# A change to a kernel

A Trainium2 kernel in raw Bass. Each change is traced through the code before it is run; then its result is given, and at the end why.

## The inputs

From the reference program:

~~~python
kernel_name = 'mk_hybrid_d4_jaxref_r8_8521d3'
~~~

The reference program's inputs, by name, type and shape:

~~~text
L0_attn_a_X: float32 [8, 512, 128]
L0_attn_a_Wq: float32 [128, 128]
L0_attn_a_Wv: float32 [128, 128]
L0_attn_a_q_norm_w: float32 [16, 8]
L0_attn_a_v_norm_w: float32 [16, 8]
L0_attn_b_Wq: float32 [128, 128]
L0_attn_b_Wk: float32 [128, 128]
L0_attn_b_Wv: float32 [128, 128]
L0_ffn_gate_w: float32 [8, 128]
L0_ffn_expert_bias: float32 [8]
L0_ffn_w_up: float32 [8, 512, 128]
L0_ffn_w_down: float32 [8, 128, 512]
L1_attn_a_Wqkv: float32 [128, 384]
L1_attn_a_bqkv: float32 [384]
L1_attn_a_Wout: float32 [128, 128]
L1_attn_a_bout: float32 [128]
L1_attn_b_Wk: float32 [128, 128]
L1_attn_b_Wq: float32 [128, 128]
L1_attn_b_Wv: float32 [128, 128]
L1_ffn_Wg: float32 [128, 8]
L1_ffn_bg: float32 [8]
L1_ffn_W1: float32 [8, 128, 512]
L1_ffn_b1: float32 [8, 512]
L1_ffn_W2: float32 [8, 512, 128]
L1_ffn_b2: float32 [8, 128]
L2_attn_a_Wq: float32 [128, 128]
L2_attn_a_bq: float32 [128]
L2_attn_a_Wk: float32 [128, 128]
L2_attn_a_bk: float32 [128]
L2_attn_a_Wv: float32 [128, 128]
L2_attn_a_bv: float32 [128]
L2_attn_a_Wo: float32 [128, 128]
L2_attn_a_bo: float32 [128]
L2_attn_b_w_qkv: float32 [128, 384]
L2_attn_b_w_proj: float32 [128, 128]
L2_attn_b_b_proj: float32 [128]
L2_attn_b_ln_gamma: float32 [128]
L2_attn_b_ln_beta: float32 [128]
L2_ffn_w_gate: float32 [352, 128]
L2_ffn_w_up: float32 [352, 128]
L2_ffn_w_down: float32 [128, 352]
L3_attn_a_qkv_w: float32 [384, 128]
L3_attn_a_qkv_b: float32 [384]
L3_attn_a_proj_w: float32 [128, 128]
L3_attn_a_proj_b: float32 [128]
L3_attn_b_w_norm_in: float32 [128]
L3_attn_b_w_norm_out: float32 [128]
L3_attn_b_router_w1: float32 [128, 64]
L3_attn_b_router_w2: float32 [64, 3]
L3_attn_b_router_b2: float32 [3]
L3_attn_b_ttt_w1: float32 [128, 32]
L3_attn_b_ttt_b1: float32 [32]
L3_attn_b_ttt_w2: float32 [32, 32]
L3_attn_b_ttt_b2: float32 [32]
L3_attn_b_lambdas: float32 [8]
L3_attn_b_slr_wq1: float32 [128, 32]
L3_attn_b_slr_wq2: float32 [128, 32]
L3_attn_b_slr_wk1: float32 [128, 32]
L3_attn_b_slr_wk2: float32 [128, 32]
L3_attn_b_slr_wv: float32 [128, 32]
L3_attn_b_slr_wo: float32 [32, 128]
L3_attn_b_slr_lam: float32 []
L3_attn_b_landmarks: float32 [64, 128]
L3_attn_b_mix_w: float32 [256, 128]
L3_attn_b_bus_compress: float32 [128, 128]
L3_attn_b_bus_expand: float32 [128, 128]
L3_attn_b_bus_publish: float32 [128, 128]
L3_ffn_w_gate: float32 [352, 128]
L3_ffn_w_up: float32 [352, 128]
L3_ffn_w_down: float32 [128, 352]
~~~

## The kernel

This version passes the check below. Parts that the changes do not touch are left out, as marked.

~~~python
import math
from contextlib import ExitStack
import numpy as np
import concourse.bass as bass
from concourse import mybir
FP32 = mybir.dt.float32
BF16 = mybir.dt.bfloat16
I32 = mybir.dt.int32
U32 = mybir.dt.uint32
ALU = mybir.AluOpType
ACT = mybir.ActivationFunctionType
AX = mybir.AxisListType
B, S, D = 8, 512, 128
# ... lines 14 to 16 left out
H, HD = 16, 8
# ... lines 18 to 32 left out
class Signal:
    def __init__(self, sem):
        self.sem, self.base, self.per = sem, PRIME, 0
    def begin(self, per):
        self.per = per
# ... lines 38 to 41 left out
    def upto(self, n):
        return self.base + n
    def end(self, rounds):
        self.base += rounds * self.per
class Chain:
    def __init__(self, signal, eng, i, passed=None):
        self.s, self.eng, self.i, self.k, self.passed = signal, eng, i, 0, passed
    def link(self, ins):
        self.k += 1
        ins.then_inc(self.s.sem, 1)
        self.eng.wait_ge(self.s.sem, self.s.at(self.i, self.k))
        if self.passed is not None:
            self.eng.sem_inc(self.passed, 1)
    def close(self):
        assert self.k <= self.s.per, (self.k, self.s.per)
        if self.s.per > self.k:
            self.eng.sem_inc(self.s.sem, self.s.per - self.k)
class Core:
    def __init__(self, nc, ctx):
        self.nc, self.ctx = nc, ctx
# ... lines 62 to 65 left out
    def begin(self, **per):
        out = []
        for name, n in per.items():
            s = self.signals[name]
            s.begin(n)
            out.append(s)
        return out
# ... lines 73 to 75 left out
class Landed:
    def __init__(self, core, name):
        self.sem, self.count = core.ctx.enter_context(core.nc.semaphore(name)), 0
# ... lines 79 to 108 left out
def load_stage(core, dram):
    nc = core.nc
    core.pool_passed = core.ctx.enter_context(nc.semaphore("pool_passed"))
    core.w = {}
    core.X = core.sb("X", [P, NT, D])
    core.XN = core.sb("XN", [P, NT, D])
    core.XNT = core.sb("XNT", [P, NT * P])
    core.identf = core.sb("identf", [P, P])
    core.identb = core.sb("identb", [P, P], BF16)
    core.mask_qk = core.sb("mask_qk", [P, P], BF16)
    core.mask_kq = core.sb("mask_kq", [P, P], BF16)
    core.pair_q = core.sb("pair_q", [P, P], BF16)
    core.pair_k = core.sb("pair_k", [P, P], BF16)
    core.ones_rows = core.sb("ones_rows", [24, S], BF16)
    core.pick_rows = core.sb("pick_rows", [3 * 32, B, P], BF16)
    core.keep_kq = core.sb("keep_kq", [P, P])
    core.ones = core.sb("ones", [P, P])
    core.iota8 = core.sb("iota8", [P, 8])
    core.minus_half = core.sb("minus_half", [P, 8])
    core.grid_base = core.sb("grid_base", [P, 1])
    core.w_inT = core.sb("w_inT", [P, 2 * HID])
    core.w_outT = core.sb("w_outT", [P, 3, D])
    core.onesb = core.sb("onesb", [P, P], BF16)
    core.earlier = core.sb("earlier", [P, P], BF16)
    core.rank8 = core.sb("rank8", [P, 8])
    core.tri8 = core.sb("tri8", [P, 8, 8])
    core.iota_blocks = core.sb("iota_blocks", [P, ROUTED])
    core.zeros = core.sb("zeros", [P, D])
    core.rows_in = nc.dram_tensor("rows_in", [2 * ROUTED * P, D], FP32).ap()
    core.rows_out = nc.dram_tensor("rows_out", [2 * ROUTED * P, D], FP32).ap()
    core.cleared = Landed(core, "rows_cleared")
    core.clears = 4
    core.scattered = [Landed(core, f"scattered{h}") for h in range(2)]
    core.fetched = [Landed(core, f"fetched{k}") for k in range(3)]
    core.stored = [Landed(core, f"rows_stored{h}") for h in range(2)]
    core.gathered = [Landed(core, f"gathered{b}") for b in range(B)]
    core.room_up = core.sb("room_up", [P, 8, S])
    core.room_down = core.sb("room_down", [P, 8, TB, D])
    core.pieces_stored = [Landed(core, f"{n}_pieces_stored") for n in "qk"]
    core.stack_ready = [Landed(core, f"stack_ready{half}") for half in range(2)]
    core.max_placed = [Landed(core, f"max_placed{half}") for half in range(2)]
    core.ones_placed = Landed(core, "ones_placed")
    core.loads2 = core.ctx.enter_context(nc.semaphore("weights2_loaded"))
    core.work_base = None
    made = core.ctx.enter_context(nc.semaphore("constants_made"))
    done = core.ctx.enter_context(nc.semaphore("x_loaded"))
    core.loads = core.ctx.enter_context(nc.semaphore("weights_loaded"))
    core.dram, core.loads2_count = dram, 0
    dram_now = {name: src for name, src in dram.items() if name not in LATER}
    core.loads_pending = 16 * (len(dram_now) - 1)
# ... lines 159 to 161 left out
    with nc.Block() as block:
        @block.sync
        def _(sp):
            sp.dma_start(core.X[:, :, :], token_view(dram["X"])).then_inc(done, 16)
            for name, src in dram_now.items():
                if name != "X":
                    dst = core.w[name][tuple(slice(0, x) for x in src.shape)]
                    sp.dma_start(dst, src).then_inc(core.loads, 16)
            sp.wait_ge(done, 16)
        @block.vector
        def _(dve):
            for s in core.signals.values():
                dve.sem_inc(s.sem, PRIME)
        @block.gpsimd
        def _(pool):
# ... lines 177 to 212 left out
            pool.memset(core.grid_base[:, :], GRID_BASE).then_inc(made, 1)
# ... lines 214 to 228 left out
def store_stage(core, out):
    nc = core.nc
    stored = core.ctx.enter_context(nc.semaphore("stored"))
    with nc.Block() as block:
        @block.sync
        def _(sp):
            sp.dma_start(token_view(out), core.X[:, :, :]).then_inc(stored, 16)
            sp.wait_ge(stored, 16)
def norm_stage(core, name, turned=True):
    nc = core.nc
    with ExitStack() as ctx:
# ... lines 240 to 242 left out
        rstd = ctx.enter_context(nc.sbuf_tensor(f"{name}_rstd", [P, 2, TB], FP32))
        ps = ctx.enter_context(nc.psum_tensor(f"{name}_ps", [P, 4, S], FP32))
        sig = core.begin(dve_step=1, stats_ready=1, rstd_ready=1, norm_ready=1, pool_norm_ready=1, normT_in_psum=1,
                         normT_ready=1)
        dve_step, stats_ready, rstd_ready, norm_ready, pool_norm_ready, normT_in_psum, normT_ready = sig
        block = ctx.enter_context(nc.Block())
# ... lines 249 to 251 left out
            def _(sp):
                sp.wait_ge(core.loads, pending)
# ... lines 254 to 260 left out
        def _(dve):
            ch = Chain(dve_step, dve, 0)
            for b in range(B + 1):
                u = b % 2
                if b < B:
                    for t in range(TB):
                        st = dve.bn_stats(stats[:, u, t, :], core.X[:, b * TB + t, :])
                    ch.link(st)
                    if b >= 2:
                        dve.wait_ge(pool_norm_ready.sem, pool_norm_ready.upto(b - 1))
                    for t in range(TB):
                        ag = dve.bn_aggr(mv[:, u, t, :], stats[:, u, t, :])
                    ch.link(ag)
                    dve.tensor_scalar(var[:, u, :], mv[:, u, :, 1], LN_EPS, None, ALU.add).then_inc(stats_ready.sem, 1)
                if b > 0:
                    normalise(dve, b - 1, (0, 1)).then_inc(norm_ready.sem, 1)
            dve_step.per = ch.k
        @block.gpsimd
        def _(pool):
            for b in range(B):
                u = b % 2
                pool.wait_ge(stats_ready.sem, stats_ready.upto(b + 1))
                if b >= 2:
                    pool.wait_ge(norm_ready.sem, norm_ready.upto(b - 1))
                pool.tensor_tensor(rstd[:, u, :], var[:, u, :], core.minus_half[:, 0:TB], ALU.pow).then_inc(rstd_ready.sem, 1)
                normalise(pool, b, (2, 3)).then_inc(pool_norm_ready.sem, 1)
        if turned:
            @block.tensor
            def _(pe):
                for b in range(B):
                    if b >= 4:
                        pe.wait_ge(normT_ready.sem, normT_ready.upto(b - 3))
                    pe.wait_ge(norm_ready.sem, norm_ready.upto(b + 1))
                    for t in range(TB):
                        if t == 2:
                            pe.wait_ge(pool_norm_ready.sem, pool_norm_ready.upto(b + 1))
                        tr = pe.transpose(ps[:, b % 4, t * P:(t + 1) * P], core.XN[:, b * TB + t, :], core.identf[:, :])
                    tr.then_inc(normT_in_psum.sem, 1)
            @block.scalar
            def _(act):
                for b in range(B):
                    act.wait_ge(normT_in_psum.sem, normT_in_psum.upto(b + 1))
                    act.activation(core.XNT[:, b * S:(b + 1) * S], ps[:, b % 4, :], ACT.Copy).then_inc(normT_ready.sem, 1)
    for s in sig[1:5]:
        s.per = B
    for s in sig[5:]:
        s.per = B * turned
    core.end(1, sig)
class RowNorm:
    def __init__(self, core, sb, banks, passes=1):
        self.core, self.banks, self.passes = core, banks, passes
# ... lines 312 to 316 left out
        self.sig = core.begin(row_stats_ready=B, row_rstd_ready=B, row_bias_ready=B, row_norm_ready=B, rowT_in_psum=B, rowT_ready=B)
# ... lines 318 to 336 left out
    def normalise(self, act, b):
        act.wait_ge(self.bias_ready.sem, self.bias_ready.upto(b + 1))
        for n in range(b % B * TB, (b % B + 1) * TB):
            e = act.activation(self.core.XN[:, n, :], self.core.X[:, n, :], ACT.Identity, bias=self.shift[:, n:n + 1],
                               scale=self.rstd[:, n:n + 1])
        e.then_inc(self.norm_ready.sem, 1)
    def normalise_tile(self, act, b, t):
# ... lines 344 to 346 left out
        e = act.activation(self.core.XN[:, n, :], self.core.X[:, n, :], ACT.Identity, bias=self.shift[:, n:n + 1],
                           scale=self.rstd[:, n:n + 1])
# ... lines 349 to 371 left out
def heads_attention_stage(core, name, w, wo=None, bo=None, qk_bias=None, v_bias=None, rope=None, eps=0.0,
                          out_norm=None, grouped=False, carry=False):
    nc = core.nc
    scale = 1.0 if grouped else 1.0 / math.sqrt(HD)
# ... lines 376 to 384 left out
    ALL = B * STEPS
# ... lines 386 to 391 left out
    with ExitStack() as ctx:
# ... lines 393 to 433 left out
        sig = core.begin(spare_ready=1, spare_read=1, first_piece=1, q_pieces_ready=1, k_pieces_ready=1, scores_ready=1, scores_read=1,
# ... lines 435 to 442 left out
        if grouped:
            flat_stored = own.enter_context(nc.semaphore(f"{name}_flat_stored"))
            regrouped = [own.enter_context(nc.semaphore(f"{name}_{n}_regrouped")) for n in "qk"]
        block = ctx.enter_context(nc.Block())
# ... lines 447 to 516 left out
        def _(sp):
            def store_pieces(n, a):
                sp.wait_ge(pieces_ready[a].sem, pieces_ready[a].upto(n + 1))
                if n >= 1:
                    for half in range(2):
                        sp.wait_ge(stack_ready[half].sem, stack_ready[half].after(4 * n))
# ... lines 523 to 526 left out
            def place_stack(n, half):
                for a in range(2):
                    sp.wait_ge(pieces_stored[a].sem, pieces_stored[a].after(PLACES * (n + 1)))
                if n >= 2:
                    sp.wait_ge(scoresT_ready.sem, scoresT_ready.upto((n - 2) * STEPS + (2 * half + 2) * L))
                for a, dst in enumerate((qs[n % 2], ks[n % 2])):
                    for hh in range(2):
                        sp.dma_start(dst[64 * hh:64 * hh + STACK, 4 * half:4 * half + 4, :],
                                     stack[a, :, 2 * hh + half].rearrange("k d c s -> k d (c s)")).then_inc(stack_ready[half].sem, 16)
            def place_max(n):
                b, half = n // 2, n % 2
                sp.wait_ge(spare_read.sem, spare_read.upto(use["max", n] + 1))
                for hh in range(2):
                    sp.dma_start(qs[b % 2][64 * hh + M_ROW:64 * hh + M_ROW + 3, 4 * half:4 * half + 4, :],
                                 mT[12 * hh:12 * hh + 12, :]).then_inc(max_placed[half].sem, 16)
# ... lines 542 to 678 left out
        def _(act):
            def exponentials(T, b, g, l):
# ... lines 681 to 685 left out
                act.activation(probs(n % 3, c, 0)[:, 2 * p:2 * p + 2, :], ps_t[:, :, 0:width[c]],
                               ACT.Exp, scale=scale).then_inc(probs_ready.sem, 1)
# ... lines 688 to 817 left out
        def _(dve):
# ... lines 819 to 828 left out
            def split_maxima(n):
                b, half = n // 2, n % 2
                dve.wait_ge(scores_read.sem, scores_read.upto(b * STEPS + (2 * half + 2) * L))
# ... lines 832 to 851 left out
            def subtract_first(what, n):
# ... lines 853 to 856 left out
                dve.tensor_tensor(turn[a][1][:, :], ps_x[:, :], piece[a][0][:, :], ALU.subtract).then_inc(spare_read.sem, 1)
# ... lines 858 to 957 left out
    spare_ready.per = spare_read.per = len(use)
    scores_ready.per = scores_read.per = scoresT_ready.per = probs_ready.per = ALL
    probs_kept.per = ALL * causal
    max_ready.per = 2 * B
    q_pieces_ready.per = k_pieces_ready.per = B
    first_piece.per = 2 * B * (rope is None and not grouped)
    pv_ready.per, pv_read.per = B * QUADS * NC, B * QUADS
    bias_added.per = B * out_normed
    stats_ready.per = rstd_ready.per = B * out_normed
    out_ready.per = B * (out_normed or grouped)
    out_read.per = B
    v_ready.per = B * grouped
# ... lines 970 to 976 left out
def batch_norm_stage(core, name):
    nc = core.nc
    with ExitStack() as ctx:
# ... lines 980 to 992 left out
        sig = core.begin(dve_step=1, stats_ready=1, out_ready=1, sum_ready=1, rstd_ready=1, row_bias_ready=1, norm_ready=B)
        dve_step, stats_ready, out_ready, sum_ready, rstd_ready, shift_ready, norm_ready = sig
        made = ctx.enter_context(nc.semaphore(f"{name}_made"))
        block = ctx.enter_context(nc.Block())
# ... lines 997 to 999 left out
        def _(dve):
            ch = Chain(dve_step, dve, 0)
            dve.memset(average[:, :], 1.0 / P).then_inc(made, 1)
            for b in range(B):
                for t in range(TB):
                    e = dve.bn_stats(stats[:, b, t, :], core.XN[:, b * TB + t, :])
            ch.link(e)
            for b in range(B):
                e = dve.bn_aggr(mv[:, b, :], stats[:, b, :, :].rearrange("p t s -> p (t s)"))
            ch.link(e)
            dve.tensor_copy(both[:, 0, :], mv[:, :, 0])
            ch.link(dve.tensor_tensor(sq[:, :], mv[:, :, 0], mv[:, :, 0], ALU.mult))
            dve.tensor_tensor(both[:, 1, :], sq[:, :], mv[:, :, 1], ALU.add).then_inc(stats_ready.sem, 1)
            dve.wait_ge(out_ready.sem, out_ready.upto(1))
            ch.link(dve.tensor_copy(mean[:, :, :], ps[:, :, :]))
            ch.link(dve.tensor_tensor(msq[:, :], mean[:, 0, :], mean[:, 0, :], ALU.mult))
            ch.link(dve.tensor_tensor(var[:, :], mean[:, 1, :], msq[:, :], ALU.subtract))
            dve.tensor_scalar(var[:, :], var[:, :], LN_EPS, None, ALU.add).then_inc(sum_ready.sem, 1)
            dve.wait_ge(rstd_ready.sem, rstd_ready.upto(1))
            dve.scalar_tensor_tensor(shift[:, :], mean[:, 0, :], -1.0, rstd[:, :], ALU.mult, ALU.mult).then_inc(shift_ready.sem, 1)
            for b in range(B):
                dve.wait_ge(norm_ready.sem, norm_ready.upto(b + 1))
                e = dve.tensor_tensor(batch(core.X, b), batch(core.X, b), batch(core.XN, b), ALU.add)
            ch.link(e)
            dve_step.per = ch.k
        @block.gpsimd
        def _(pool):
            pool.wait_ge(sum_ready.sem, sum_ready.upto(1))
            pool.tensor_tensor(rstd[:, :], var[:, :], core.minus_half[:, 0:1].broadcast_to([P, B]), ALU.pow).then_inc(rstd_ready.sem, 1)
        @block.tensor
        def _(pe):
            pe.wait_ge(made, 1)
            pe.wait_ge(stats_ready.sem, stats_ready.upto(1))
            pe.matmul(ps[:, :, :].rearrange("p a b -> p (a b)"), average[:, :], both[:, :, :].rearrange("p a b -> p (a b)"),
                      start=True, stop=True).then_inc(out_ready.sem, 1)
        @block.scalar
        def _(act):
            act.wait_ge(shift_ready.sem, shift_ready.upto(1))
            for b in range(B):
                act.activation(batch(core.XN, b), batch(core.XN, b), ACT.Identity, bias=shift[:, b:b + 1],
                               scale=rstd[:, b:b + 1]).then_inc(norm_ready.sem, 1)
    core.end(1, sig)
def single_head_attention_stage(core, name, w):
    nc = core.nc
    scale = 1.0 / math.sqrt(D)
    with ExitStack() as ctx:
# ... lines 1046 to 1062 left out
        sig = core.begin(dve_step=1, qT_in_psum=B + 1, qT_ready=B + 1, tokens_in_psum=B, v_ready=B, scores_ready=B * TB,
# ... lines 1064 to 1066 left out
        block = ctx.enter_context(nc.Block())
# ... lines 1068 to 1129 left out
        def _(act):
# ... lines 1131 to 1140 left out
            act.activation(wqk[:, :], ps_q[:, 0:D], ACT.Copy, scale=scale).then_inc(qT_ready.sem, 1)
# ... lines 1142 to 1159 left out
        def _(pool):
            for i in range(-2, B + 2):
                if 0 <= i + 2 < B:
                    rows.roots(pool, i + 2)
                if 0 <= i - 2 < B:
                    b = i - 2
                    pool.wait_ge(out_read.sem, out_read.upto(b + 1))
                    x = core.X[:, b * TB:(b + 1) * TB, :]
                    pool.tensor_tensor(x, x, y[b % 2][:, :, :], ALU.add).then_inc(out_added.sem, 1)
# ... lines 1169 to 1204 left out
def linear_attention_stage(core, name, w, masks, v_scale):
    nc = core.nc
    ROWS, WAVES = 4, 4
    ALL = B * WAVES
    with ExitStack() as ctx:
# ... lines 1210 to 1230 left out
        sig = core.begin(dve_step=1, v_zeroed=1, tokens_in_psum=1, squares_ready=1, sums_ready=1, roots_ready=1, v_ready=1,
# ... lines 1232 to 1236 left out
        block = ctx.enter_context(nc.Block())
# ... lines 1238 to 1324 left out
        def _(sp):
            for rows in (core.rows_in, core.rows_out):
                for k in range(core.clears // 2):
                    n = 2 * ROUTED * P // (core.clears // 2)
                    sp.dma_start(rows[k * n:(k + 1) * n, :].rearrange("(k p) d -> p k d", p=P),
                                 core.zeros[:, :].rearrange("p (a d) -> p a d", a=1).broadcast_to([P, n // P, D])).then_inc(core.cleared.sem, 16)
        @block.scalar
        def _(act):
            def squares(b):
# ... lines 1334 to 1336 left out
                act.activation(sq[:, :, :], ps_p[:, :, :], ACT.Square).then_inc(squares_ready.sem, 1)
# ... lines 1338 to 1348 left out
            def read_output(b):
                act.wait_ge(pv_ready.sem, pv_ready.upto((b + 1) * WAVES))
                act.activation(oT[:, :], ps_o[:, :], ACT.Copy, scale=v_scale).then_inc(oT_ready.sem, 1)
# ... lines 1352 to 1462 left out
    v_zeroed.per = 2
    kT_ready.per = scores_ready.per = scores_copied.per = upper_kept.per = lower_kept.per = pv_ready.per = ALL
    for s in (tokens_in_psum, squares_ready, sums_ready, roots_ready, v_ready, qT_in_psum, qT_ready, state_in_psum, state_ready,
              oT_ready, back_in_psum, out_ready, out_added):
        s.per = B
    core.end(1, sig)
def batch_attention_stage(core, name, w, bias, wo, bo):
    nc = core.nc
    scale = HD ** -0.5
    TURNS, HALF = TB, B // 2
# ... lines 1473 to 1475 left out
    with ExitStack() as ctx:
# ... lines 1477 to 1506 left out
        sig = core.begin(dve_step=1, pool_step=1, stats_ready=TURNS, rstd_ready=TURNS, shifted_ready=TURNS, norm_ready=TURNS,
# ... lines 1508 to 1514 left out
        block = ctx.enter_context(nc.Block())
# ... lines 1516 to 1539 left out
        def _(pe):
            def token_transposes(i):
                pe.wait_ge(norm_ready.sem, norm_ready.upto(i + 1))
                for n in range(2):
                    if i >= 1:
                        pe.wait_ge(xT_ready.sem, xT_ready.upto(2 * (i - 1) + n + 1))
# ... lines 1546 to 1550 left out
            def projections(i):
                if i == 0:
                    pe.wait_ge(weight_ready.sem, weight_ready.upto(2))
                for b in range(B):
                    if b % HALF == 0:
                        pe.wait_ge(xT_ready.sem, xT_ready.upto(2 * i + b // HALF + 1))
# ... lines 1557 to 1578 left out
            def att_transposes(i):
                pe.wait_ge(attn_ready.sem, attn_ready.upto(i + 1))
                for n in range(2):
                    pe.wait_ge(xT_ready.sem, xT_ready.upto(2 * min(i + 2, TURNS - 1) + n + 1))
# ... lines 1583 to 1608 left out
        def _(act):
            def normalise(i):
                act.wait_ge(shift_ready.sem, shift_ready.upto(i + 1))
                for b in range(B):
                    a = act.activation(core.XN[:, tile(b, i), :], core.X[:, tile(b, i), :], ACT.Identity,
                                       bias=shift[:, i, b:b + 1], scale=rstd[:, i, b:b + 1])
                a.then_inc(norm_ready.sem, 1)
            def read_tokens(i):
                if i >= 2:
                    act.wait_ge(proj_in_psum.sem, proj_in_psum.upto(B * (i - 1)))
                for n in range(2):
                    act.wait_ge(xT_in_psum.sem, xT_in_psum.upto(2 * i + n + 1))
                    act.activation(xT[i % 2][:, HALF * n:HALF * (n + 1), :], ps_t[n][:, :, :], ACT.Copy).then_inc(xT_ready.sem, 1)
# ... lines 1622 to 1627 left out
            def exponentials(i):
                act.wait_ge(scores_ready.sem, scores_ready.upto(i + 1))
                x = e[i % 2][:, :, :, :]
                act.activation(x, x, ACT.Exp, scale=scale).then_inc(probs_ready.sem, 1)
# ... lines 1632 to 1691 left out
        def _(dve):
# ... lines 1693 to 1709 left out
            def scores(i):
# ... lines 1711 to 1720 left out
                dve.tensor_tensor(e[i % 2][:, :, :, :], sc[:, :, :, :],
                                  top[:, :, :].rearrange("p b (h a) -> p b h a", a=1).broadcast_to([P, B, H, B]),
                                  ALU.subtract).then_inc(scores_ready.sem, 1)
# ... lines 1724 to 1776 left out
def mixer_stage(core, name, w, meanT):
    nc = core.nc
    DH, SLOTS, NR = 32, 64, 3
    RMS_EPS = 1.1920929e-07
    scale, land_scale = 1.0 / math.sqrt(DH), 1.0 / math.sqrt(D)
    ALL = NT
    with ExitStack() as ctx:
# ... lines 1784 to 1830 left out
        sig = core.begin(dve_step=1, pool_step=1, stats_ready=1, rstd_ready=1, norm_ready=1, pool_norm_ready=1, normT_in_psum=1,
# ... lines 1832 to 1841 left out
        started = ctx.enter_context(nc.semaphore(f"{name}_started"))
        block = ctx.enter_context(nc.Block())
# ... lines 1844 to 1959 left out
        def _(act):
# ... lines 1961 to 1984 left out
            def read_context(b):
# ... lines 1986 to 1990 left out
                act.activation(ctxT[:, :], ps_x[:, :], ACT.Copy, scale=weight[:, b:b + 1]).then_inc(context_ready.sem, 1)
# ... lines 1992 to 1999 left out
            def route_hidden():
                act.wait_ge(route_in_psum.sem, route_in_psum.upto(1))
                act.activation(hidden[:, :], ps_x[0:SLOTS, 0:B], ACT.Silu, scale=1.0 / S).then_inc(silu_ready.sem, 1)
# ... lines 2003 to 2043 left out
        def _(pool):
# ... lines 2045 to 2091 left out
            pool_step.per = ch.k
        @block.vector
        def _(dve):
            ch = Chain(dve_step, dve, 0)
# ... lines 2096 to 2108 left out
            def rescale(b):
# ... lines 2110 to 2113 left out
                for t in range(TB):
                    e = dve.tensor_scalar(xr[u][:, t, :], core.X[:, b * TB + t, :], mv[:, u, t, 0:1], rstd[:, u, 1, t:t + 1],
                                          ALU.subtract, ALU.mult)
# ... lines 2117 to 2191 left out
            dve_step.per = ch.k
# ... lines 2193 to 2195 left out
        s.per = B
    for s in (scores_ready, max_ready, probs_ready, ratio_ready, diag_ready, attn_ready, attnT_in_psum, attnT_ready):
        s.per = ALL
    route_in_psum.per = 4
    core.end(1, sig)
def bus_stage(core, name, w, meanT):
    nc = core.nc
    with ExitStack() as ctx:
# ... lines 2204 to 2211 left out
        in_psum = ctx.enter_context(nc.semaphore(f"{name}_in_psum"))
        copied = ctx.enter_context(nc.semaphore(f"{name}_copied"))
        block = ctx.enter_context(nc.Block())
        @block.tensor
        def _(pe):
            pe.matmul(ps_c[:, :], w["l3b_bus"][:, 0:D], meanT[:, :], start=True, stop=True).then_inc(in_psum, 1)
            pe.wait_ge(copied, 1)
            pe.matmul(ps_p[:, :], w["l3b_bus"][:, D:2 * D], summary[:, :], start=True, stop=True).then_inc(in_psum, 1)
            pe.wait_ge(copied, 2)
            for b in range(B):
                mm = pe.matmul(ps_y[:, b, :], published[:, b, :], w["l3b_bus"][:, 2 * D:3 * D], start=True, stop=True)
            mm.then_inc(in_psum, 1)
        @block.vector
        def _(dve):
            dve.wait_ge(in_psum, 1)
            dve.tensor_copy(summary[:, :], ps_c[:, :]).then_inc(copied, 1)
            dve.wait_ge(in_psum, 2)
            dve.tensor_copy(published[:, :, :], ps_p[:, :].rearrange("p (b a) -> p b a", a=1).broadcast_to([P, B, P])).then_inc(copied, 1)
            dve.wait_ge(in_psum, 3)
            dve.tensor_scalar(y[:, :, :], ps_y[:, :, :], 0.1, None, ALU.mult).then_inc(copied, 1)
            dve.wait_ge(copied, 3)
            x = core.X[:, :, :].rearrange("p (b t) d -> p b t d", b=B)
            dve.tensor_tensor(x, x, y[:, :, :].rearrange("p b (a d) -> p b a d", a=1).broadcast_to([P, B, TB, D]),
                              ALU.add).then_inc(copied, 1)
def routed_experts_stage(core, name, w, bias, up, down, top2=False, b1=None, b2=None):
    nc = core.nc
    NE, NC = 8, 4
    K = 2 if top2 else 1
    HALVES, HT = 2, NT // 2
    HB = HT * K + NE
    GROUP = 4
    HG = HB // GROUP
    ALL, RING = HALVES * HG, 3
    TILES = B // HALVES
    with ExitStack() as ctx:
# ... lines 2247 to 2262 left out
        blocks = sb("blocks", [P, HALVES, NE])
        upto = sb("upto", [P, HALVES, NE, NE])
# ... lines 2265 to 2295 left out
        sig = core.begin(dve_step=1, proj_in_psum=1, shifted_ready=1, exp_ready=1, chosen_ready=1, counts_in_psum=1, slots_ready=1,
                         owners_ready=1, b1_ready=1, xT_in_psum=1, xT_ready=1, up_ready=1, act_ready=1, down_ready=1, down_read=1,
                         stats_ready=1, roots_ready=1, own_up_ready=1)
        (dve_step, proj_in_psum, shifted_ready, exp_ready, chosen_ready, counts_in_psum, slots_ready, owners_ready, b1_ready,
         xT_in_psum, xT_ready, up_ready, act_ready, down_ready, down_read, stats_ready, roots_ready, own_up_ready) = sig
        cleared, scattered, fetched, stored, gathered = core.cleared, core.scattered, core.fetched, core.stored, core.gathered
        rows_in, rows_out = core.rows_in, core.rows_out
        block = ctx.enter_context(nc.Block())
# ... lines 2304 to 2315 left out
        def _(sp):
            def fetch(G):
                if G % HG == 0:
                    sp.wait_ge(scattered[G // HG].sem, scattered[G // HG].after(HT * K))
                if G >= RING:
                    sp.wait_ge(xT_in_psum.sem, xT_in_psum.upto(G - RING + 1))
                sp.dma_start(x_in[G % RING][:, :, :], group_rows(rows_in, G)).then_inc(fetched[G % RING].sem, 16)
            def store(G):
                sp.wait_ge(down_read.sem, down_read.upto(G + 1))
                sp.dma_start(group_rows(rows_out, G), y[G % 2][:, :, :]).then_inc(stored[G % 2].sem, 16)
            for G in range(RING - 1):
                fetch(G)
            for G in range(ALL):
                if G + RING - 1 < ALL:
                    fetch(G + RING - 1)
                store(G)
        @block.gpsimd
        def _(pool):
            for b in range(B):
                rows.roots(pool, b)
            pool.wait_ge(cleared.sem, 16 * core.clears)
            def scatter(h):
                for t in range(h * HT, (h + 1) * HT):
                    for k in range(K):
                        if h > 0:
                            pool.wait_ge(up_ready.sem, up_ready.upto((h - 1) * HB + (t - h * HT) * K + k + 1))
                        pool.indirect_dma_start(rows_in[:, :], bass.IndirectOffsetOnAxis(slot_u[k][:, t:t + 1], 0),
                                                core.XN[:, t, :], None).then_inc(scattered[h].sem, 16)
            def gather(h):
                for k in range(2):
                    pool.wait_ge(stored[k].sem, stored[k].after(HG * (h + 1) // 2))
                for t in range(h * HT, (h + 1) * HT):
                    for k in range(K):
                        if h + 1 < HALVES:
                            pool.wait_ge(up_ready.sem, up_ready.upto((h + 1) * HB + (t - h * HT) * K + k + 1))
                        pool.indirect_dma_start(back[h][k][:, t - h * HT, :], None, rows_out[:, :],
                                                bass.IndirectOffsetOnAxis(slot_u[k][:, t:t + 1], 0)).then_inc(gathered[t // TB].sem, 16)
            pool.wait_ge(slots_ready.sem, slots_ready.upto(1))
            scatter(0)
            scatter(1)
            gather(0)
            gather(1)
        @block.tensor
        def _(pe):
# ... lines 2360 to 2378 left out
            def transposes(G):
                pe.wait_ge(fetched[G % RING].sem, fetched[G % RING].after(G // RING + 1))
                if G >= 2:
                    pe.wait_ge(xT_ready.sem, xT_ready.upto(G - 1))
# ... lines 2383 to 2386 left out
            def up_product(j):
                G, k = j // GROUP, j % GROUP
                owners[j] = pe.value_load(owner_i[0:1, j:j + 1], min_val=0, max_val=NE - 1)
                if k == 0:
                    pe.wait_ge(xT_ready.sem, xT_ready.upto(G + 1))
                pe.wait_ge(own_up_ready.sem, own_up_ready.upto(j + 1))
                if j >= 4:
                    pe.wait_ge(act_ready.sem, act_ready.upto(j - 3))
# ... lines 2395 to 2397 left out
                mm.then_inc(up_ready.sem, 1)
            def down_product(j):
                G, k = j // GROUP, j % GROUP
                e = owners.pop(j)
                pe.wait_ge(act_ready.sem, act_ready.upto(j + 1))
# ... lines 2403 to 2424 left out
        def _(act):
# ... lines 2426 to 2438 left out
            for j in range(ALL * GROUP):
                act.wait_ge(up_ready.sem, up_ready.upto(j + 1))
# ... lines 2441 to 2444 left out
                else:
                    for c in range(NC):
                        a = act.activation(hT[j % 3][:, c, :], ps_u[j % 4][:, c, :], ACT.Gelu,
                                           bias=b1_block[:, j // HB, j % HB, c:c + 1])
                a.then_inc(act_ready.sem, 1)
# ... lines 2450 to 2456 left out
        def _(dve):
            ch = Chain(dve_step, dve, 0)
# ... lines 2459 to 2471 left out
            ch.link(dve.tensor_tensor(logits[:, :, :], ps_l[:, :, :],
                                      bias[:, :].rearrange("p (a e) -> p a e", a=1).broadcast_to([P, NT, NE]), ALU.add))
            if top2:
                ch.link(dve.tensor_reduce(row_max[:, :], logits[:, :, :], AX.X, ALU.max))
                dve.tensor_tensor(logits[:, :, :], logits[:, :, :], over_experts(row_max[:, :]), ALU.subtract).then_inc(shifted_ready.sem, 1)
# ... lines 2477 to 2496 left out
            ch.link(dve.tensor_reduce(blocks[:, :, :], over[:, :, :, :], AX.X, ALU.add))
            for h in range(HALVES):
                e = dve.tensor_tensor(upto[:, h, :, :], blocks[:, h, :].rearrange("p (a e) -> p a e", a=1).broadcast_to([P, NE, NE]),
# ... lines 2500 to 2502 left out
            ch.link(dve.tensor_tensor(base[:, :, :], block_end[:, :, :], blocks[:, :, :], ALU.subtract))
# ... lines 2504 to 2546 left out
            def read_xT(G):
                dve.wait_ge(xT_in_psum.sem, xT_in_psum.upto(G + 1))
                if G >= 2:
                    dve.wait_ge(up_ready.sem, up_ready.upto((G - 1) * GROUP))
                dve.tensor_copy(xT[G % 2][:, :, :], ps_t[G % 2][:, :, :]).then_inc(xT_ready.sem, 1)
# ... lines 2552 to 2556 left out
            def combine(b):
# ... lines 2558 to 2583 left out
                for t in range(TB):
                    e = dve.tensor_scalar(part[0][:, t, :], part[0][:, t, :], mv[:, t, 0:1], rstd[:, t:t + 1], ALU.subtract, ALU.mult)
                ch.link(e)
                ch.link(dve.tensor_tensor(xb, xb, part[0], ALU.add))
            def fetch_up(j):
                if j >= 3:
                    dve.wait_ge(up_ready.sem, up_ready.upto(j - 2))
# ... lines 2591 to 2607 left out
            dve_step.per = ch.k
    shifted_ready.per = exp_ready.per = int(top2)
    b1_ready.per = int(b1 is not None)
    xT_in_psum.per = xT_ready.per = down_read.per = ALL
    own_up_ready.per = up_ready.per = act_ready.per = down_ready.per = ALL * GROUP
    stats_ready.per = roots_ready.per = B * top2
    core.end(1, sig)
# ... lines 2615 to 2625 left out
        def _(sp):
            for name, room in ((f"{layer}_up", core.room_up), (f"{layer}_down", core.room_down)):
                core.w[name] = room
                src = core.dram[name]
                sp.dma_start(room[tuple(slice(0, x) for x in src.shape)], src).then_inc(core.loads2, 16)
                core.loads2_count += 16
# ... lines 2632 to 2640 left out
BLOCK = 16
HID = 352
CHUNKS = ((0, 128), (128, 256), (256, 352))
GRID_BASE = 1.2 * 2.0 ** 22
GRID_SCALE = math.sqrt(0.8 * 2.0 ** 22) / 2.12
def quantize(ch, dve, out, x, v, power, scale, inv):
    rows, blocks = scale.shape
    def wide(s):
        return s.rearrange("p (n a) -> p n a", a=1).broadcast_to([rows, blocks, BLOCK])
    ch.link(dve.tensor_reduce(scale, x, AX.X, ALU.max, apply_absolute_value=True))
    ch.link(dve.tensor_scalar(scale, scale, 1.0 / 6.0, 1e-12, ALU.mult, ALU.max))
    ch.link(dve.reciprocal(inv, scale))
    ch.link(dve.tensor_scalar(inv, inv, 1.0 - 2.0 ** -23, None, ALU.mult))
    ch.link(dve.tensor_tensor(v, x, wide(inv), ALU.mult))
# ... lines 2655 to 2657 left out
    ch.link(dve.tensor_tensor(v, v, power, ALU.subtract))
    return dve.tensor_tensor(out, v, wide(scale), ALU.mult)
def quantized_weights_stage(core, name, w_in, w_out):
# ... lines 2661 to 2663 left out
    with ExitStack() as ctx:
# ... lines 2665 to 2670 left out
        scale = sb("scale", [P, 64])
# ... lines 2672 to 2674 left out
        sig = core.begin(dve_step=32, quant_ready=2, quantT_in_psum=1)
        dve_step, quant_ready, quantT_in_psum = sig
        block = ctx.enter_context(nc.Block())
        @block.vector
        def _(dve):
            ch = Chain(dve_step, dve, 0)
            quantize(ch, dve, a[0:R, :, :], w_in[0:R, :, :].rearrange("p t (n c) -> p (t n) c", c=BLOCK),
                     v[0:R, :, :], power[0:R, :, :], scale[0:R, :], inv[0:R, :]).then_inc(quant_ready.sem, 1)
            dve.wait_ge(quant_ready.sem, quant_ready.at(0, 1))
            quantize(ch, dve, b[:, :, :], w_out[:, :].rearrange("p (n c) -> p n c", c=BLOCK),
                     v[:, 0:22, :], power[:, 0:22, :], scale[:, 0:22], inv[:, 0:22]).then_inc(quant_ready.sem, 1)
            dve.wait_ge(quantT_in_psum.sem, quantT_in_psum.at(0, 1))
            for n in range(2):
                dve.tensor_copy(w_inT[:, n * HID:(n + 1) * HID], ps_in[n][:, :])
            for c, (lo, hi) in enumerate(CHUNKS):
                dve.tensor_copy(w_outT[0:hi - lo, c, :], ps_out[c][0:hi - lo, :])
            ch.close()
        @block.tensor
        def _(pe):
            pe.wait_ge(quant_ready.sem, quant_ready.at(0, 2))
            aw = a[:, :, :].rearrange("p (t n) c -> p t (n c)", t=8)
            for t in range(8):
                pe.transpose(ps_in[t // 4][:, (t % 4) * R:(t % 4 + 1) * R], aw[0:R, t, :], core.identf[0:R, 0:R])
            bw = b[:, :, :].rearrange("p n c -> p (n c)")
            for c, (lo, hi) in enumerate(CHUNKS):
                tr = pe.transpose(ps_out[c][0:hi - lo, :], bw[:, lo:hi], core.identf[:, :])
            tr.then_inc(quantT_in_psum.sem, 1)
    core.end(1, sig)
def quantized_ffn_stage(core, name):
# ... lines 2704 to 2706 left out
    ALL = NT // T2
    NX, NH = T2 * D // BLOCK, T2 * HID // BLOCK
    W = T2 * P
    with ExitStack() as ctx:
# ... lines 2711 to 2714 left out
        x_scale = [sb(f"x_scale{u}", [P, 2 * NX]) for u in range(2)]
        x_inv = [sb(f"x_inv{u}", [P, 2 * NX]) for u in range(2)]
        x_v = [sb(f"x_v{u}", [P, NX, BLOCK]) for u in range(2)]
        x_step = [sb(f"x_step{u}", [P, NX, BLOCK]) for u in range(2)]
        xq = [sb(f"xq{u}", [P, T2, D]) for u in range(2)]
        xT = [sb(f"xT{u}", [P, W]) for u in range(2)]
        sg = [sb(f"sg{u}", [P, HID]) for u in range(T2)]
        h = sb("h", [P, T2, HID])
        scale = [sb(f"scale{u}", [P, NH]) for u in range(2)]
        inv = sb("inv", [P, NH])
        v = [sb(f"v{u}", [P, NH, BLOCK]) for u in range(2)]
        square = [sb(f"square{u}", [P, NH, BLOCK]) for u in range(2)]
        hq = [sb(f"hq{u}", [P, T2, HID]) for u in range(2)]
        hT = [sb(f"hT{u}", [P, 3, W]) for u in range(2)]
        ps_x = psum("ps_x", [P, W])
# ... lines 2730 to 2741 stand in the diff
        def blocks(x):
            return x.rearrange("p t (n c) -> p (t n) c", c=BLOCK)
        def x_tiles(u):
# ... lines 2745 to 2774 stand in the diff
            def scales_x(b):
                sc, i = x_scale[b % 2][:, :], x_inv[b % 2][:, :]
                if b >= 2:
                    dve.wait_ge(xq_ready.sem, xq_ready.upto(2 * (b - 1)))
                ch.link(dve.tensor_reduce(sc, blocks(core.XN[:, b * TB:(b + 1) * TB, :]), AX.X, ALU.max, apply_absolute_value=True))
# ... lines 2780 to 2785 stand in the diff
                    dve.tensor_tensor(h[:, t, :], sg[t][:, :], ps_g[t][:, 1, 0:HID], ALU.mult).then_inc(mul_done.sem, 1)
            def divide_h(u):
                dve.wait_ge(mul_done.sem, mul_done.upto((u + 1) * T2))
                sc, i = scale[u % 2][:, :], inv[:, :]
                ch.link(dve.tensor_reduce(sc, blocks(h[:, :, :]), AX.X, ALU.max, apply_absolute_value=True))
                ch.link(dve.tensor_scalar(sc, sc, 1.0 / 6.0, 1e-12, ALU.mult, ALU.max))
                ch.link(dve.reciprocal(i, sc))
                ch.link(dve.tensor_scalar(i, i, 1.0 - 2.0 ** -23, None, ALU.mult))
                dve.tensor_tensor(v[u % 2][:, :, :], blocks(h[:, :, :]), wide(i, NH), ALU.mult).then_inc(v_ready.sem, 1)
            def round_h(u):
                dve.wait_ge(squares_ready.sem, squares_ready.upto(u + 1))
                if u >= 2:
                    dve.wait_ge(quantT_in_psum.sem, quantT_in_psum.upto(2 * (u - 1)))
                x, q = v[u % 2][:, :, :], square[u % 2][:, :, :]
                ch.link(dve.scalar_tensor_tensor(x, q, GRID_BASE, x, ALU.add, ALU.add))
                ch.link(dve.scalar_tensor_tensor(x, q, GRID_BASE, x, ALU.add, ALU.subtract, reverse1=True))
                dve.tensor_tensor(blocks(hq[u % 2][:, :, :]), x, wide(scale[u % 2][:, :], NH), ALU.mult).then_inc(quant_ready.sem, 1)
            def add(u):
                x = core.X[:, u * T2:(u + 1) * T2, :]
                dve.wait_ge(out_ready.sem, out_ready.upto(u + 1))
# ... lines 2806 to 2819 stand in the diff
            add(ALL - 1)
            dve_step.per = ch.k
        @block.tensor
        def _(pe):
            def transpose_x(u):
                pe.wait_ge(xq_ready.sem, xq_ready.upto(u + 1))
                if u >= 1:
                    pe.wait_ge(xT_ready.sem, xT_ready.upto(u))
                for t in range(T2):
                    tr = pe.transpose(ps_x[:, t * P:(t + 1) * P], xq[u % 2][:, t, :], core.identf[:, :])
                tr.then_inc(xqT_in_psum.sem, 1)
            def input_products(u):
                pe.wait_ge(xT_ready.sem, xT_ready.upto(u + 1))
                for t in range(T2):
                    if u >= 1:
                        pe.wait_ge(mul_done.sem, mul_done.upto((u - 1) * T2 + t + 1))
# ... lines 2836 to 2838 left out
                    mm.then_inc(up_ready.sem, 1)
# ... lines 2840 to 2859 left out
                transpose_x(u)
                input_products(u)
            transpose_x(3)
            for u in range(ALL):
                transpose_h(u)
                if u + 3 < ALL:
                    input_products(u + 3)
                output_products(u)
                if u + 4 < ALL:
                    transpose_x(u + 4)
        @block.scalar
# ... lines 2871 to 2879 stand in the diff
            def read_xT(u):
                act.wait_ge(xqT_in_psum.sem, xqT_in_psum.upto(u + 1))
                if u >= 2:
                    act.wait_ge(up_ready.sem, up_ready.upto((u - 1) * T2))
                act.activation(xT[u % 2][:, :], ps_x[:, :], ACT.Copy).then_inc(xT_ready.sem, 1)
            def gates(u):
                for t in range(T2):
                    act.wait_ge(up_ready.sem, up_ready.upto(u * T2 + t + 1))
                    act.activation(sg[t][:, :], ps_g[t][:, 0, 0:HID], ACT.Silu).then_inc(act_ready.sem, 1)
            def read_hT(u):
                act.wait_ge(quantT_in_psum.sem, quantT_in_psum.upto(2 * u + 1))
                if u >= 2:
                    act.wait_ge(out_ready.sem, out_ready.upto(u - 1))
                act.activation(hT[u % 2][:, 0:2, :], ps_h[:, 0, :].rearrange("p (c s) -> p c s", s=W),
                               ACT.Copy).then_inc(quantT_ready.sem, 1)
                act.wait_ge(quantT_in_psum.sem, quantT_in_psum.upto(2 * u + 2))
                lo, hi = CHUNKS[2]
                act.activation(hT[u % 2][0:hi - lo, 2, :], ps_h[0:hi - lo, 1, 0:W], ACT.Copy).then_inc(quantT_ready.sem, 1)
            steps_x(0)
            steps_x(1)
            read_xT(0)
# ... lines 2901 to 2918 stand in the diff
                    gates(u + 3)
    x_inv_ready.per = B
    for s in (x_v_ready, x_step_ready, xq_ready, xqT_in_psum, xT_ready, v_ready, squares_ready, quant_ready, out_ready, out_read):
        s.per = ALL
    for s in (up_ready, act_ready, mul_done, quantT_in_psum, quantT_ready):
        s.per = 2 * ALL
    core.end(1, sig)
def layer2_ffn(core, name, first):
    if first:
        quantized_weights_stage(core, name + "_w", core.w["l2f_in"], core.w["l2f_out"])
# ... lines 2929 to 2935 left out
def attention_program(nc, dram, out, stages):
    with ExitStack() as ctx:
        core = Core(nc, ctx)
        for name in SIGNALS:
            core.signals[name] = Signal(ctx.enter_context(nc.semaphore(name)))
# ... lines 2941 to 2998 left out
def lay_out(a):
# ... lines 3000 to 3006 left out
    hh, half, d, c4 = np.meshgrid(np.arange(2), np.arange(2), np.arange(HD), np.arange(4), indexing="ij")
    head = 2 * (4 * half + c4) + hh
# ... lines 3009 to 3017 left out
    ch = np.arange(D)
# ... lines 3019 to 3079 left out
~~~

## The check

Each version is built for the chip and then run in the instruction-level simulator with its race detector on. The run must end, and the outputs must be finite and agree with the reference within bounds. A version can fail by a data race, a semaphore race, a deadlock, NaN or inf, wrong values, a read of memory that it has not written, or a refusal by the build. The simulator fills memory that was never written with NaN and refuses most reads of bytes that still belong to an earlier tile.

## Change 1, to the kernel above

~~~diff
--- before.py
+++ after.py
@@ -2730,12 +2730,11 @@
         ps_g = [psum(f"ps_g{n}", [P, 2, S]) for n in range(T2)]
         ps_h = psum("ps_h", [P, 2, S])
         ps_o = psum("ps_o", [P, T2, D])
-        sig = core.begin(dve_step=1, pool_step=1, x_inv_ready=1, x_v_ready=1, x_step_ready=1, xq_ready=1, xqT_in_psum=1, xT_ready=1,
+        sig = core.begin(dve_step=1, x_inv_ready=1, x_v_ready=1, x_step_ready=1, xq_ready=1, xqT_in_psum=1, xT_ready=1,
                          up_ready=1, act_ready=1, mul_done=1, v_ready=1, squares_ready=1, quant_ready=1, quantT_in_psum=1,
                          quantT_ready=1, out_ready=1, out_read=1)
-        (dve_step, pool_step, x_inv_ready, x_v_ready, x_step_ready, xq_ready, xqT_in_psum, xT_ready, up_ready, act_ready, mul_done,
+        (dve_step, x_inv_ready, x_v_ready, x_step_ready, xq_ready, xqT_in_psum, xT_ready, up_ready, act_ready, mul_done,
          v_ready, squares_ready, quant_ready, quantT_in_psum, quantT_ready, out_ready, out_read) = sig
-        x_squared = ctx.enter_context(nc.semaphore(f"{name}_x_squared"))
         block = ctx.enter_context(nc.Block())
         def wide(s, n):
             return s.rearrange("p (n a) -> p n a", a=1).broadcast_to([P, n, BLOCK])
@@ -2745,30 +2744,6 @@
             return core.XN[:, u * T2:(u + 1) * T2, :]
         def half(u):
             return slice(u % 2 * NX, (u % 2 + 1) * NX)
-        @block.gpsimd
-        def _(pool):
-            ch = Chain(pool_step, pool, 0)
-            def divide_x(u):
-                pool.wait_ge(x_inv_ready.sem, x_inv_ready.upto(u // 2 + 1))
-                if u >= 2:
-                    pool.wait_ge(xq_ready.sem, xq_ready.upto(u - 1))
-                pool.tensor_tensor(x_v[u % 2][:, :, :], blocks(x_tiles(u)), wide(x_inv[u // 2 % 2][:, half(u)], NX),
-                                   ALU.mult).then_inc(x_v_ready.sem, 1)
-            def round_x(u):
-                pool.wait_ge(x_step_ready.sem, x_step_ready.upto(u + 1))
-                if u >= 2:
-                    pool.wait_ge(xqT_in_psum.sem, xqT_in_psum.upto(u - 1))
-                x, p = x_v[u % 2][:, :, :], x_step[u % 2][:, :, :]
-                ch.link(pool.tensor_tensor(x, x, p, ALU.add))
-                ch.link(pool.tensor_tensor(x, x, p, ALU.subtract))
-                pool.tensor_tensor(blocks(xq[u % 2][:, :, :]), x, wide(x_scale[u // 2 % 2][:, half(u)], NX),
-                                   ALU.mult).then_inc(xq_ready.sem, 1)
-            divide_x(0)
-            for u in range(ALL):
-                if u + 1 < ALL:
-                    divide_x(u + 1)
-                round_x(u)
-            pool_step.per = ch.k
         @block.vector
         def _(dve):
             ch = Chain(dve_step, dve, 0)
@@ -2780,6 +2755,21 @@
                 ch.link(dve.tensor_scalar(sc, sc, 1.0 / 6.0, 1e-12, ALU.mult, ALU.max))
                 ch.link(dve.reciprocal(i, sc))
                 dve.tensor_scalar(i, i, 1.0 - 2.0 ** -23, None, ALU.mult).then_inc(x_inv_ready.sem, 1)
+            def divide_x(u):
+                if u >= 2:
+                    dve.wait_ge(xq_ready.sem, xq_ready.upto(u - 1))
+                dve.wait_ge(x_inv_ready.sem, x_inv_ready.upto(u // 2 + 1))
+                dve.tensor_tensor(x_v[u % 2][:, :, :], blocks(x_tiles(u)), wide(x_inv[u // 2 % 2][:, half(u)], NX),
+                                  ALU.mult).then_inc(x_v_ready.sem, 1)
+            def round_x(u):
+                dve.wait_ge(x_step_ready.sem, x_step_ready.upto(u + 1))
+                if u >= 2:
+                    dve.wait_ge(xqT_in_psum.sem, xqT_in_psum.upto(u - 1))
+                x, q = x_v[u % 2][:, :, :], x_step[u % 2][:, :, :]
+                ch.link(dve.scalar_tensor_tensor(x, q, GRID_BASE, x, ALU.add, ALU.add))
+                ch.link(dve.scalar_tensor_tensor(x, q, GRID_BASE, x, ALU.add, ALU.subtract, reverse1=True))
+                dve.tensor_tensor(blocks(xq[u % 2][:, :, :]), x, wide(x_scale[u // 2 % 2][:, half(u)], NX),
+                                  ALU.mult).then_inc(xq_ready.sem, 1)
             def multiply(u):
                 for t in range(T2):
                     dve.wait_ge(act_ready.sem, act_ready.upto(u * T2 + t + 1))
@@ -2806,14 +2796,25 @@
                 dve.tensor_tensor(x, x, ps_o[:, :, :], ALU.add).then_inc(out_read.sem, 1)
             scales_x(0)
             scales_x(1)
+            divide_x(0)
+            divide_x(1)
+            for u in range(4):
+                round_x(u)
+                divide_x(u + 2)
+                if u % 2 == 1:
+                    scales_x(u // 2 + 2)
             multiply(0)
             divide_h(0)
             for u in range(ALL):
                 if u + 1 < ALL:
                     multiply(u + 1)
                     divide_h(u + 1)
-                if u % 2 == 0 and u // 2 + 2 < B:
-                    scales_x(u // 2 + 2)
+                if u + 4 < ALL:
+                    round_x(u + 4)
+                if u % 2 == 1 and u // 2 + 4 < B:
+                    scales_x(u // 2 + 4)
+                if u + 6 < ALL:
+                    divide_x(u + 6)
                 round_h(u)
                 if u >= 1:
                     add(u - 1)
@@ -2871,9 +2872,7 @@
         def _(act):
             def steps_x(u):
                 act.wait_ge(x_v_ready.sem, x_v_ready.upto(u + 1))
-                act.activation(x_step[u % 2][:, :, :], x_v[u % 2][:, :, :], ACT.Square, scale=GRID_SCALE).then_inc(x_squared, 1)
-                act.wait_ge(x_squared, u + 1)
-                act.activation(x_step[u % 2][:, :, :], x_step[u % 2][:, :, :], ACT.Identity, bias=core.grid_base[:, :]).then_inc(x_step_ready.sem, 1)
+                act.activation(x_step[u % 2][:, :, :], x_v[u % 2][:, :, :], ACT.Square, scale=GRID_SCALE).then_inc(x_step_ready.sem, 1)
             def squares(u):
                 act.wait_ge(v_ready.sem, v_ready.upto(u + 1))
                 act.activation(square[u % 2][:, :, :], v[u % 2][:, :, :], ACT.Square, scale=GRID_SCALE).then_inc(squares_ready.sem, 1)
@@ -2901,18 +2900,18 @@
             gates(0)
             steps_x(2)
             read_xT(1)
+            steps_x(3)
             squares(0)
             gates(1)
-            steps_x(3)
             read_xT(2)
             squares(1)
             gates(2)
             for u in range(ALL):
+                if u + 4 < ALL:
+                    steps_x(u + 4)
                 if u + 3 < ALL:
                     read_xT(u + 3)
                 read_hT(u)
-                if u + 4 < ALL:
-                    steps_x(u + 4)
                 if u + 2 < ALL:
                     squares(u + 2)
                 if u + 3 < ALL:
~~~

### Trace

1. The diff in order.
   - Signals: `pool_step` leaves `sig` and its unpacking, and the semaphore `x_squared` goes.
   - The `@block.gpsimd` body goes (`divide_x`, `round_x`; buffers `x_v`, `x_step`, `xq`, `x_inv`, `x_scale`; waits on `x_inv_ready`, `xq_ready`, `x_step_ready`, `xqT_in_psum`).
   - Both functions reappear on Vector, with `scalar_tensor_tensor` forming the grid.
   - The Vector schedule gets a prologue for u = 0..3, and in the loop `round_x(u + 4)`, `scales_x(u // 2 + 4)`, `divide_x(u + 6)`.
   - `steps_x` becomes one Square, incrementing `x_step_ready`.
   - In the Scalar schedule `steps_x(3)` moves before `squares(0)`, and `steps_x(u + 4)` moves to the head of each trip.

2. Signals. `sig` and the tuple lose the same name at the same position, so each of the other 17 names keeps its signal. `x_squared` has no remaining user. `pool_step` gets no increments here, and `core.end(1, sig)` is given a list without it. `x_inv_ready.per = B` is 8; `x_v_ready`, `x_step_ready` and `xq_ready` have per = ALL. The prologue calls and the pairing `u // 2` with batch b of TB = 4 tiles give T2 = 2 and ALL = 16.

3. Coverage. `divide_x` runs for 0, 1, then 2..5, then u + 6 for u = 0..9, giving 6..15: 16 calls. `round_x` runs for 0..3, then 4..15: 16 calls. `scales_x` runs for 0, 1, then 2 and 3 (u = 1, 3), then 4..7 (u = 1, 3, 5, 7): 8 calls. All match the per values. `dve_step.per = ch.k` follows the last link.

4. Does Vector read its own `x_inv` too early? The Trainium skill's VectorE page says the DRAIN does not make a same-engine read-after-write safe. `divide_x(u)` waits `x_inv_ready.upto(u // 2 + 1)`, which is incremented by the last `tensor_scalar` of the batch. `divide_x(4)` needs 3, and `scales_x(2)` ran in prologue trip 1. `divide_x(8)`, at u = 2, needs 5, and `scales_x(4)` ran at u = 1. `divide_x(14)`, at u = 8, needs 8, and `scales_x(7)` ran at u = 7. Each is satisfied by earlier instructions.

5. Is `x_v` finished when `round_x` reads it? Its only wait for that is `x_step_ready.upto(u + 1)`. That increment comes from the Square, which itself waited `x_v_ready.upto(u + 1)`, incremented by the divide. The order is transitive. Inside `round_x` both grid steps go through `ch.link`, which waits on each completion before the next read or rewrite of `x`. `x_scale` was written under links before `x_inv_ready`, which the divide observed.

6. Slot reuse of `x_v`, `x_step` and `xq`. `divide_x(u)` waits `xq_ready.upto(u - 1)`, meaning `round_x(u - 2)` has completed. For `divide_x(2)` that is 1, and `round_x(0)` came before. For `divide_x(6)`, at u = 0, it is 5, with `round_x(4)` just before. For `divide_x(15)`, at u = 9, it is 14, with `round_x(13)` in the same trip. The Square of u - 2 was finished before that round. `steps_x(u)` overwrites `x_step[u % 2]` only after `x_v_ready` u + 1, hence after `round_x(u - 2)` read it. `xq[u % 2]` is guarded by `xqT_in_psum.upto(u - 1)`.

7. Reuse of `x_scale` and `x_inv`. `scales_x(2)` waits `xq_ready` 2 and follows `round_x(1)`. `scales_x(4)`, at u = 1, waits 6 and follows `round_x(5)`. `scales_x(7)`, at u = 7, waits 12 and follows `round_x(11)`. Those rounds depend on divides that read the old `x_inv`, so both buffers are free. A self-wait ahead of its own increment does not occur.

8. Deadlock in the prologue? Vector's `round_x(2)` needs `x_step_ready` 3, that is `steps_x(2)`, which Scalar issues after `gates(0)`. `gates(0)` needs `input_products(0)`, which has no `mul_done` wait at u = 0 and needs only `read_xT(0)`. `round_x(3)` needs `steps_x(3)`, which stands after `read_xT(1)`, which needs `transpose_x(1)`. That needs `xq_ready` 2 and `xT_ready` 1, both available. Some PE lines are left out; the printed order is transpose then product, ending with `transpose_x(3)`. `input_products(1)` needs `mul_done` from `multiply(0)`, after the prologue, but `round_x(3)` needs only `xqT_in_psum` 2, from before it. The old position of `steps_x(3)`, after `squares(0)`, would have needed `divide_h(0)`; the move avoids this cycle.

9. Deadlock at loop u = 0? Vector does `multiply(1)` (gates(1), after `squares(0)` with `v_ready` 1) and `divide_h(1)`. `round_x(4)` then needs `steps_x(4)`. Scalar first passes `read_xT(2)`, `squares(1)` with `v_ready` 2, and `gates(2)`, whose product needs `mul_done` 3 and 4 from `multiply(1)`. All come earlier. `xqT_in_psum` 3 comes from `transpose_x(2)`. Then `round_h(0)` has `squares_ready` 1.

10. Trip u = 1: `multiply(2)` uses `gates(2)`. `round_x(5)` needs `steps_x(5)`, so Scalar must finish `read_xT(3)`, `read_hT(0)`, `squares(2)` and `gates(3)`. `read_hT(0)` has `round_h(0)`; `squares(2)` has `divide_h(2)`; `gates(3)` needs `input_products(3)` with `mul_done` 6 from `multiply(2)`. `xqT_in_psum` 4 is `transpose_x(3)`, before the PE loop. No cycle.

11. Middle trip u = 2: `round_x(6)` needs `steps_x(6)`, behind `read_xT(4)`, `read_hT(1)`, `squares(3)` and `gates(4)`. `read_xT(4)` needs `transpose_x(4)`, with `xq_ready` 5 and after `output_products(0)`. `gates(4)` needs `mul_done` 8 from `multiply(3)`, already issued. `round_x(6)` also needs `xqT_in_psum` 5, the same `transpose_x(4)`. At u = 11 `round_x(15)` needs `xqT_in_psum` 14, from `transpose_x(13)` in PE trip 9, and `steps_x(15)` in Scalar trip 11, behind `gates(13)`, whose product needs `mul_done` 26 from `multiply(12)`, issued in this trip's head. The pattern holds to the end.

12. Values. Before: p = fl(square + GRID_BASE), then x + p, then minus p. Now the first instruction gives (q + GRID_BASE) + x. The second, with `reverse1=True`, gives x - (q + GRID_BASE), the sign that `round_h` uses with identical arguments. VectorE computes in fp32, so the same rounded p arises twice. `q` is written by the Square with the same `GRID_SCALE`. The operands are SBUF tensors starting at partition 0, legal for VectorE, including the broadcast scale.

13. Weighing. No suspicion remains open on the printed lines. The riskiest new access is Vector's read of `x_v` in `round_x`, which it wrote itself; `dve.wait_ge(x_step_ready.sem, x_step_ready.upto(u + 1))` closes it through Scalar. The schedule across three engines is tight but acyclic, apart from unseen PE lines. The forecast is a pass.

Verdict before the run: it passes the check (chance of passing: 90 in 100).

### Result

The version passed the check. It also gave the right result on a Trainium2 chip.

## Why change 1 passed

A near version deadlocked:

~~~text
DeadlockException: Deadlock detected!
simulate(): machine quiescent with 34 timeline(s) still parked — deadlock:
  core 0 I-38668: parked on SemWait { wait: SyncWait { sync_type: semaphore, id: 172, ant_name: Some("x_inv_ready"), wait_mode: sem_ge_imm, wait_value: Some(12), wait_reg: None }, receive_overhead_ns: 7 }
  core 0 I-39188: parked on SemWait { wait: SyncWait { sync_type: semaphore, id: 139, ant_name: Some("quant_ready"), wait_mode: sem_ge_imm, wait_value: Some(11), wait_reg: None }, receive_overhead_ns: 29 }
[cut]
~~~

From that version to this one:

~~~diff
--- before.py
+++ after.py
@@ -2802,6 +2802,6 @@
                 round_x(u)
                 divide_x(u + 2)
-                if u == 1:
-                    scales_x(2)
+                if u % 2 == 1:
+                    scales_x(u // 2 + 2)
             multiply(0)
             divide_h(0)
@@ -2812,6 +2812,6 @@
                 if u + 4 < ALL:
                     round_x(u + 4)
-                if u % 2 == 1 and u // 2 + 3 < B:
-                    scales_x(u // 2 + 3)
+                if u % 2 == 1 and u // 2 + 4 < B:
+                    scales_x(u // 2 + 4)
                 if u + 6 < ALL:
                     divide_x(u + 6)
~~~

`divide_x(u)` waits in Vector's own stream on `x_inv_ready.upto(u // 2 + 1)`. The count comes from `scales_x` calls earlier in that same stream, so a call placed after the wait can never run.

The wait that the near version misses first is in loop trip u = 0. There `divide_x(u + 6)` is `divide_x(6)` and needs four `scales_x` calls. The prologue supplies them: `scales_x(0)`, `scales_x(1)`, then, through `if u % 2 == 1:` with `scales_x(u // 2 + 2)`, batches 2 and 3. In the loop, `scales_x(u // 2 + 4)` at u = 1 supplies batch 4 before `divide_x(8)` at u = 2 asks for five.

The near version made only `scales_x(0)`, `scales_x(1)` and `scales_x(2)` before its loop and left `scales_x(3)` to loop trip 1. Its `divide_x(6)` in trip 0 waited for a fourth increment that stood later on the same queue. The message shows a wait on `x_inv_ready` for 12, likely base 8 plus 4. It also shows a wait on `quant_ready` for 11, likely base 10 plus 1, the tensor queue waiting for `round_h(0)`, which Vector issues after the stuck `divide_x(6)`. The value of `PRIME` is not printed, so both bases are inferred. The rule comes from the code, and the message agrees with it.

The trace in hindsight. The forecast was right. Step 4 decided it: it set `divide_x` demands against earlier `scales_x` calls. Its sample of 4, 8 and 14 omitted `divide_x(6)`, the first wait the near version misses. That wait needs 4, and the prologue supplies 4. The sampled `divide_x(8)` would also expose the near ordering, which has only four calls before trip 2.

Step 9 walked trip 0 without that wait. Step 13 ranked the `x_v` read as riskiest, while the near run points to the `x_inv_ready` order. Steps 8 to 11 rest partly on PE lines left out, as steps 8 and 13 say. The pass settles the doubt about a cycle there, and the chip result supports the values of step 12.

To carry over. When software-pipelined producer and consumer calls share one engine's queue, count for the prologue and the first loop trips how many producer calls precede each consumer's wait, starting with the consumer that runs furthest ahead.
